# A change to a kernel

A Trainium2 kernel in raw Bass. Each change is traced through the code before it is run; then its result is given, and at the end why.

## The inputs

From the reference program:

~~~python
kernel_name = 'mk_xattn_seq_d2_seqx_r4_9bab84'
~~~

The reference program's inputs, by name, type and shape:

~~~text
x: float32 [8, 256, 256]
ctx_768: float32 [8, 77, 192]
mask_BxS2_if1: int32 [8, 77]
L0_xattn_ln1_g: float32 [4, 256]
L0_xattn_ln1_b: float32 [4, 256]
L0_xattn_w_qkv: float32 [4, 256, 3072]
L0_xattn_w_sa_o: float32 [4, 1024, 256]
L0_xattn_b_sa_o: float32 [4, 256]
L0_xattn_ln2_g: float32 [4, 256]
L0_xattn_ln2_b: float32 [4, 256]
L0_xattn_w_q: float32 [4, 256, 1024]
L0_xattn_w_kv: float32 [4, 192, 2048]
L0_xattn_w_ca_o: float32 [4, 1024, 256]
L0_xattn_b_ca_o: float32 [4, 256]
L0_xattn_ln3_g: float32 [4, 256]
L0_xattn_ln3_b: float32 [4, 256]
L0_xattn_w_ff1: float32 [4, 256, 1024]
L0_xattn_b_ff1: float32 [4, 1024]
L0_xattn_w_ff2: float32 [4, 1024, 256]
L0_xattn_b_ff2: float32 [4, 256]
L1_xattn_Wq: float32 [256, 2048]
L1_xattn_Wk: float32 [192, 2048]
L1_xattn_Wv: float32 [192, 2048]
L1_xattn_Wo: float32 [2048, 256]
L1_xattn_gamma: float32 [256]
L1_xattn_beta: float32 [256]
~~~

## The kernel

This version passes the check below. Parts that the changes do not touch are left out, as marked.

~~~python
from contextlib import ExitStack
import concourse.bass as bass
from concourse import mybir
F32 = mybir.dt.float32
F32R = mybir.dt.float32r
I32 = mybir.dt.int32
ALU = mybir.AluOpType
ACT = mybir.ActivationFunctionType
AX = mybir.AxisListType
P = 128
L = 4
B = 8
S = 256
C = 256
H = 16
D = 64
KC = 77
KP = 78
HF = 8
EPS = 1e-5
SCALE = D ** -0.5
SCALE_F = 256 ** -0.5
NPAIR = H // 2
CH = 1024
NA_LOW, NB, NC, NA_HIGH = 4, 8, 4, 4
PER_LAYER = NA_LOW + NB + NC + NA_HIGH
NSTREAM = NA_HIGH + L * PER_LAYER
NCHUNK = NSTREAM + 12
CW = B * KP
QK_USES = NPAIR * B
LAYER_USES = 2 * QK_USES + B
# ... lines 32 to 38 stand in the diff
K_REST = {(0, 1): 2, (0, 3): 3, (0, 7): 1, (1, 1): 4, (1, 3): 5, (1, 7): 6, (2, 1): 7}
K_LAST = 7
def b_bank_uses():
    n, of = 3, {"near": 1, ("k", 0): 2}
    for b in range(B):
        for p in range(NPAIR):
            if p % 2 == 0:
                of["v", b, p // 2] = n
                n += 1
            if (b, p) in K_REST:
                of["k", K_REST[b, p]] = n
                n += 1
            if p == 5:
                of["ln", b] = n
                n += 1
    return of, n - 1
B_USE_OF, B_VUSES = b_bank_uses()
LAYER_VUSES = A_VUSES * B + B_VUSES
O_AT = 0
QK_AT = [4 * CH, 6 * CH, 7 * CH, 3 * CH]
V_AT = [5 * CH, 5 * CH + 512, 2 * CH, 2 * CH + 512]
LOW_ORDER = [0, 2, 3, 1]
LOW_HI = ({0: (0, 1), 5: (6, 7)}, {})
LOW_HI_END = ({1: (2, 3), 3: (4, 5)}, {0: (2, 3), 2: (4, 5), 4: (6, 7)})
LOW_LO = ({2: (2,), 4: (4,)}, {1: (2,), 3: (4,), 5: (6,)})
LOW_LO_END = ({0: (0, 1), 2: (3,), 4: (5,), 5: (6, 7)}, {1: (3,), 3: (5,), 5: (7,)})
A_PIECES = {0: (0,), 1: (1,), 3: (2,), 4: (3,)}
A_PIECES_FIRST = {7: (1,)}
A_PIECES_FIRST_END = {6: (0,), 7: (2, 3)}
def build(nc, x, ctx_t, mask, wts, par, rows, rows_f, out):
    with ExitStack() as ctx:
        def sb(name, shape, dt=F32):
            return ctx.enter_context(nc.sbuf_tensor(name, shape, dt))
        def sem(name):
            return ctx.enter_context(nc.semaphore(name))
        w0h, w0l = sb("w0h", [P, 8 * CH], F32R), sb("w0l", [P, 8 * CH], F32R)
        w1h, w1l = sb("w1h", [P, 8 * CH], F32R), sb("w1l", [P, 8 * CH], F32R)
        staged = sb("staged", [P, CH])
        xres = sb("xres", [P, B + 1, 2, C])
        norm = sb("norm", [P, 2, C])
        htr = norm
        hTh, hTl = sb("hTh", [P, 2, S], F32R), sb("hTl", [P, 2, S], F32R)
        prob = sb("prob", [P, 2, 512])
        with nc.sbuf_tensor("landed", [P, 6 * CH], F32) as landed:
            pass
        qkh, qkl = sb("qkh", [P, 2, 512], F32R), sb("qkl", [P, 2, 512], F32R)
        vhl = sb("vhl", [P, 2, 2, 4, 128], F32R)
        pth, ptl = sb("pth", [P, 2, 512], F32R), sb("ptl", [P, 2, 512], F32R)
        part = sb("part", [P, S])
        otr = sb("otr", [P, 2, S])
        oth, otl = sb("oth", [P, 2, S], F32R), sb("otl", [P, 2, S], F32R)
        cTh, cTl = sb("cTh", [P, 2, CW], F32R), sb("cTl", [P, 2, CW], F32R)
        kbk = sb("kbk", [P, 2, 4 * KP], F32R)
        brow = sb("brow", [P, 3, C])
        pk = sb("pk", [P, 16])
        pn = sb("pn", [P, 4])
        ident = sb("ident", [P, P])
        stats = sb("stats", [P, 2, 6])
        mv = sb("mv", [P, 2, 2])
        vare = sb("vare", [P, 2])
        rstd = sb("rstd", [P, 2])
        half = sb("half", [P, 2])
        ones = sb("ones", [P, 1])
        eps = sb("eps", [P, 1])
        pace = sb("pace", [P, 1])
        warm = sb("warm", [P, 1])
        nmax = sb("nmax", [P, 2, 4])
        nbias = sb("nbias", [P, 2, 4])
        psums = sb("psums", [P, 2, 4])
        rsum = sb("rsum", [P, 2, 4])
        sc = [ctx.enter_context(nc.psum_tensor(f"sc{i}", [P, 512], F32)) for i in range(2)]
        pt = [ctx.enter_context(nc.psum_tensor(f"pt{i}", [P, 512], F32)) for i in range(2)]
        pv = [ctx.enter_context(nc.psum_tensor(f"pv{i}", [P, 512], F32)) for i in range(2)]
        pj = ctx.enter_context(nc.psum_tensor("pj", [P, 512], F32))
        po = ctx.enter_context(nc.psum_tensor("po", [P, 512], F32))
        def f(ap):
            return ap.bitcast(F32)
        x_in = sem("x_in")
        par_in = sem("par_in")
        pn_in = sem("pn_in")
# ... lines 119 to 153 left out
        a_pv = sem("a_pv")
        a_pc = sem("a_pc")
        a_ot = sem("a_ot")
# ... lines 157 to 264 left out
        def ln_rstd(pool, n):
            pool.wait_ge(ln_mv, n + 1)
            pool.tensor_tensor(vare[:, :], mv[:, :, 1], eps[:, :].to_broadcast([P, 2]), ALU.add).then_inc(ln_ve, 1)
# ... lines 268 to 276 left out
        def ln_turn(pe, use, n, bank=pj, full=pj_full, free=pj_free):
# ... lines 278 to 284 left out
        def ln_raw(dve, st, use, bank=pj, full=pj_full, hi=pj_hi, free=pj_free):
            dve.wait_ge(full, use)
            gb = pk[:, (st - 1) * 4:st * 4] if st else pn[:, :]
            for c in range(2):
                dve.tensor_scalar(htr[:, c, :], bank[:, c * S:(c + 1) * S], gb[:, c:c + 1],
                                  gb[:, 2 + c:3 + c], ALU.mult, ALU.add).then_inc((hi, free)[c], 1)
# ... lines 291 to 296 left out
        def ln_hi(act, use, free=pj_free):
# ... lines 298 to 333 left out
                last.then_inc(w_lo, 1)
        def high_half(i):
            at = 4 * CH + i * 512
            return staged[:, i % 2 * 512:i % 2 * 512 + 512], cols(W0, at, at + 512)
        def high_hi(act, l, i):
            src, (hi, lo) = high_half(i)
            if i % 2 == 0:
                act.wait_ge(stg_in, (l * PER_LAYER + PER_LAYER + i // 2 - 2) * 16)
            act.activation(hi, src, ACT.Copy).then_inc(w_hi, 1)
        def high_lo(pool, l, i):
            src, (hi, lo) = high_half(i)
            pool.wait_ge(w_hi, (l * PER_LAYER + PER_LAYER) * 2 + i + 1)
            last = pool.tensor_tensor(lo, src, f(hi), ALU.subtract)
            if i % 2:
                last.then_inc(w_lo, 1)
        def low_half(i):
            at = LOW_ORDER[i // 2] * CH + i % 2 * 512
            return staged[:, i % 2 * 512:i % 2 * 512 + 512], cols(W0, at, at + 512)
        def low_hi(act, l, i):
            src, (hi, lo) = low_half(i)
            if i % 2 == 0:
                act.wait_ge(stg_in, (l * PER_LAYER + NA_HIGH + i // 2 - 2) * 16)
            act.activation(hi, src, ACT.Copy).then_inc(w_hi, 1)
        def low_lo(pool, l, i):
            src, (hi, lo) = low_half(i)
            pool.wait_ge(w_hi, (l * PER_LAYER + NA_HIGH) * 2 + i + 1)
            last = pool.tensor_tensor(lo, src, f(hi), ALU.subtract)
            if i % 2:
                last.then_inc(w_lo, 1)
        def a_qk_pe(pe, i, use, ln):
            pe.wait_ge(pj_free, use - 1 + GIVEN)
            pe.wait_ge(ln_hT, ln + GIVEN)
            at = QK_AT[i // 2] + (i % 2) * 512
            for qk in range(2):
                for c in range(2):
                    w = at + qk * 256 + c * P
                    last = mm3(pe, pj[:, qk * S:(qk + 1) * S], cols(W0, w, w + P),
                               (hTh[:, c, :], hTl[:, c, :]), c == 0, c == 1)
            last.then_inc(pj_full, 1)
        def a_qk_act(act, i, use):
            act.wait_ge(pj_full, use)
            act.activation(qkh[:, i % 2, 0:S], pj[:, 0:S], ACT.Copy, scale=SCALE)
            act.activation(qkh[:, i % 2, S:2 * S], pj[:, S:2 * S], ACT.Copy).then_inc(pj_hi, 1)
        def a_qk_dve(dve, i, use):
            dve.wait_ge(pj_hi, use)
            dve.scalar_tensor_tensor(qkl[:, i % 2, 0:S], pj[:, 0:S], SCALE, f(qkh[:, i % 2, 0:S]),
                                     ALU.mult, ALU.subtract)
            dve.tensor_tensor(qkl[:, i % 2, S:2 * S], pj[:, S:2 * S], f(qkh[:, i % 2, S:2 * S]), ALU.subtract)\
                .then_inc(pj_free, 1)
        def a_v_pe(pe, v, use, ln):
            i, tile = v
            pe.wait_ge(v_free, use - 1 + GIVEN)
            pe.wait_ge(ln_hT, ln + GIVEN)
            for kt in ((0, 1) if tile is None else (tile,)):
                for c in range(2):
                    w = V_AT[i] + c * 256
                    last = mm3(pe, vb[:, kt * 256:(kt + 1) * 256],
                               (hTh[:, c, kt * P:(kt + 1) * P], hTl[:, c, kt * P:(kt + 1) * P]),
                               cols(W0, w, w + 256), c == 0, c == 1)
            last.then_inc(v_full, 1)
        def v_parts(v):
            i, tile = v
            if tile is None:
                return (vhl[:, i % 2, :, :, 0:D], vhl[:, i % 2, :, :, D:2 * D],
                        vb[:, :].rearrange("p (k h d) -> p k h d", k=2, h=4))
            return (vhl[:, i % 2, tile, :, 0:D], vhl[:, i % 2, tile, :, D:2 * D],
                    vb[:, tile * 256:(tile + 1) * 256].rearrange("p (h d) -> p h d", h=4))
        def a_v_act(act, v, use):
            hi, lo, src = v_parts(v)
            act.wait_ge(v_full, use)
            act.activation(hi, src, ACT.Copy).then_inc(v_hi, 1)
        def a_v_dve(dve, v, use):
            hi, lo, src = v_parts(v)
            dve.wait_ge(v_hi, use)
            dve.tensor_tensor(lo, src, f(hi), ALU.subtract).then_inc(v_free, 1)
        def a_slot_pe(pe, a, s, mode, b0=None, c1=None):
            new, old = mode != "tail", (lambda k: s - k >= 0 or mode != "first")
            at = lambda k: old(k) and (new or s - k < 0)
            N = lambda k, j: a.heads + (s - k) * 2 + j + 1
            def out_of(k, j):
# ... lines 414 to 424 stand in the diff
                    v = vhl[:, (p // 2) % 2, kt, (p % 2) * 2 + j, :]
                    pe.matmul(o, v, pth[:, j, kt * S:(kt + 1) * S], start=kt == 0, stop=False)
                    last = pe.matmul(o, v, ptl[:, j, kt * S:(kt + 1) * S], start=False, stop=kt == 1)
                last.then_inc(a_pv, 1)
            def turn(j, k=1):
                pe.wait_ge(a_nm, N(k, j))
                if old(k + 1):
                    pe.wait_ge(a_pl, N(k + 1, j))
                for kt in range(2):
                    for q in range(2):
# ... lines 435 to 441 stand in the diff
                if old(1):
                    pe.wait_ge(a_ex, N(1, 1))
                elif a.l:
                    pe.wait_ge(c_gl, a.past)
                for q in range(2):
                    qs, ks = slice(q * P, (q + 1) * P), slice(S, 2 * S)
                    for n, (w, m) in enumerate(((qkh, qkh), (qkl, qkh), (qkh, qkl))):
                        for j in range(2):
                            r = slice(D * j, D * j + D)
                            last = pe.matmul(sc[j][:, q * S:(q + 1) * S], w[r, s % 2, qs], m[r, s % 2, ks],
                                             start=n == 0, stop=n == 2)
                            if q == 1 and n == 2:
                                last.then_inc(a_sc, 1)
            if c1:
                c_slot_pe(pe, c1, 2, "tail")
            if new and s == A_LN:
                ln_turn(pe, a.vuses + A_LN_USE, a.lns + 1, vb, v_full, v_free)
            if mode == "last" and s == 7:
                b_qk_pe(pe, 0, a.uses + NPAIR, a.lns + 2, 1)
            elif new:
                a_qk_pe(pe, (s + 1) % NPAIR, a.uses + s + 1, a.lns + (2 if s == 7 else 1))
            if b0:
                b_scores_pe(pe, b0, 0, "first")
# ... lines 465 to 471 stand in the diff
                if p == 4 and mode == "first":
                    pe.wait_ge(w_lo, a.l * PER_LAYER + NA_HIGH + 4)
                if p == 0 and mode != "first":
                    pe.wait_ge(a_xr, a.t)
                elif p == 0 and a.l:
                    pe.wait_ge(b_xr, a.l * B)
                for q in range(2):
                    qs = slice(q * P, (q + 1) * P)
                    w = O_AT + p * 256
                    last = mm3(pe, po[:, q * C:(q + 1) * C], (oth[:, p % 2, qs], otl[:, p % 2, qs]),
                               cols(W0, w, w + 256), p == 0 and q == 0, p == NPAIR - 1, lint=True)
                last.then_inc(a_op, 1)
            if new and s in A_V and not (s == 7 and mode == "last"):
                a_v_pe(pe, A_V[s], a.vuses + A_VNTH[s], a.lns + (2 if s == 7 else 1))
            if mode == "last" and s == 6:
                pe.wait_ge(w_lo, a.l * PER_LAYER + NA_HIGH + NA_LOW + NB)
                if a.l == 0:
                    pe.wait_ge(setup_g, 5)
                k_part_pe(pe, 0, a.vuses + A_VNTH[7], 0, KN)
            if mode == "last" and s == 7:
# ... lines 492 to 500 stand in the diff
            at = lambda k: old(k) and (new or s - k < 0)
            N = lambda k, j: a.heads + (s - k) * 2 + j + 1
            def hi(j):
                act.wait_ge(a_tp, N(1, j))
                if old(2):
                    act.wait_ge(a_pv, N(2, j))
                elif a.l:
# ... lines 508 to 514 stand in the diff
                act.wait_ge(a_mx, N(0, j))
                if old(1):
                    act.wait_ge(a_tp, N(1, j))
                elif a.l:
                    act.wait_ge(c_gw, a.past)
                for q in range(2):
                    last = act.activation(prob[:, j, q * S:(q + 1) * S], sc[j][:, q * S:(q + 1) * S], ACT.Exp,
                                          bias=nmax[:, j, q:q + 1], accum_out=psums[:, j, q:q + 1])
                last.then_inc(a_ex, 1)
            if at(1):
                hi(0)
            if new:
                exp(0)
            if b0:
                b_exp_act(act, b0, 0, "first")
            if mode == "first" and s == 2:
                act.wait_ge(par_in, a.l * 32 + 32)
                act.wait_ge(pn_in, a.l * 16 + 16)
            if new and s == A_LN:
# ... lines 534 to 540 stand in the diff
            if mode == "last" and s == 7:
                act.wait_ge(a_sc, a.heads + 2 * s)
                b_qk_act(act, 0, a.uses + NPAIR, 1)
            elif new:
                if old(1):
                    act.wait_ge(a_sc, a.heads + 2 * s)
                a_qk_act(act, (s + 1) % NPAIR, a.uses + s + 1)
            if b0:
                act.wait_ge(a_sc, a.heads)
                b_qk_act(act, 1, b0.uses + 1, 2)
            if new and s == 6:
                ln_hi(act, a.vuses + A_LN_USE, v_free)
            if new:
                exp(1)
            if new and s in A_V and not (s == 7 and mode == "last"):
                if old(2):
                    act.wait_ge(a_pv, N(2, 1))
                a_v_act(act, A_V[s], a.vuses + A_VNTH[s])
            if mode == "last" and s >= 6:
                act.wait_ge(a_pv, N(2, 1))
            if mode == "last" and s == 6:
                k_part_act(act, 0, a.vuses + A_VNTH[7], 0, KN)
            if mode == "last" and s == 7:
                k_part_act(act, 0, a.vuses + A_VNTH[7] + 1)
            if b0:
# ... lines 566 to 571 stand in the diff
                    low_hi(act, a.l, i)
        def a_slot_dve(dve, a, s, mode, b, b0=None):
            new, old = mode != "tail", (lambda k: s - k >= 0 or mode != "first")
            at = lambda k: old(k) and (new or s - k < 0)
            N = lambda k, j: a.heads + (s - k) * 2 + j + 1
            def top(j):
                dve.wait_ge(a_sc, N(0, j))
                dve.tensor_reduce(nmax[:, j, 0:2], sc[j][:, :].rearrange("p (q k) -> p q k", q=2), AX.X, ALU.max,
                                  negate=True).then_inc(a_mx, 1)
            def inverse(j):
                dve.wait_ge(a_ex, N(0, j))
                dve.reciprocal(rsum[:, j, 0:2], psums[:, j, 0:2]).then_inc(a_rc, 1)
            def lo(j):
                dve.wait_ge(a_ph, N(1, j))
# ... lines 586 to 592 stand in the diff
                    dve.wait_ge(b_ol, a.past)
                r = slice(D * j, D * j + D)
                dve.tensor_tensor(otr[r, p % 2, :], pv[0][r, j * S:(j + 1) * S], part[r, :], ALU.add)\
# ... lines 596 to 601 stand in the diff
                b_top_dve(dve, b0, 0)
            if at(1):
                lo(0)
            if b0:
                b_inverse_dve(dve, b0, 0)
            if new:
                top(1)
            if s == 0 and mode == "first" and a.l:
                residual(dve, c_f2, a.past, c_xr, B - 1, a.l * 24, pv[0])
            if new:
                inverse(0)
            if s == 2 and mode != "first":
                residual(dve, a_op, a.pairs, a_xr, b - 1, a.biases)
            if mode == "first" and s == 1 and a.l == 0:
                dve.wait_ge(x_next, 16)
            if mode == "first" and s == 7 and a.l == 0:
                dve.wait_ge(x_rest, 16)
            if new and s == 1:
                ln_stats(dve, following(b, mode), a.lns + 1)
            if new and s == 3:
# ... lines 622 to 628 stand in the diff
                a_qk_dve(dve, (s + 1) % NPAIR, a.uses + s + 1)
            if b0:
                b_qk_dve(dve, 1, b0.uses + 1, 2)
            if new:
                inverse(1)
            if new and s in A_V and not (s == 7 and mode == "last"):
                a_v_dve(dve, A_V[s], a.vuses + A_VNTH[s])
            if mode == "last" and s == 6:
# ... lines 637 to 644 stand in the diff
            dve.tensor_tensor(xs(b), bank[:, :].rearrange("p (q c) -> p q c", q=2), xs(b), ALU.add)\
                .then_inc(done, 1)
        def add_bias(pool, b, st):
            bias = brow[:, st:st + 1, :].to_broadcast([P, 2, C])
            pool.tensor_tensor(xs(b), xs(b), bias, ALU.add).then_inc(xb, 1)
        def pair_hi(pool, out_sem, count_out, hi_sem, m):
            pool.wait_ge(out_sem, count_out)
            pool.tensor_tensor(oth[:, m, :], otr[:, m, :], ones[:, :].to_broadcast([P, S]), ALU.mult)\
                .then_inc(hi_sem, 1)
        def pair_lo(pool, hi_sem, lo_sem, count, m):
            pool.wait_ge(hi_sem, count)
            pool.tensor_tensor(otl[:, m, :], otr[:, m, :], f(oth[:, m, :]), ALU.subtract)\
                .then_inc(lo_sem, 1)
        def a_slot_pool(pool, a, s, mode, b, l):
            new, old = mode != "tail", (lambda k: s - k >= 0 or mode != "first")
            at = lambda k: old(k) and (new or s - k < 0)
            N = lambda k, j: a.heads + (s - k) * 2 + j + 1
            def over_sum(j):
                v = prob[:, j, :].rearrange("p (q k) -> p q k", q=2)
                pool.wait_ge(a_rc, N(0, j))
                pool.tensor_tensor(v, v, rsum[:, j, 0:2].unsqueeze(2).to_broadcast([P, 2, S]),
                                   ALU.mult).then_inc(a_nm, 1)
            if new:
                over_sum(0)
                if mode == "first":
                    for i in LOW_LO[l > 0].get(s, ()):
                        low_lo(pool, l, i)
                for i in (A_PIECES_FIRST if mode == "first" else A_PIECES).get(s, ()):
                    split_piece(pool, W1, b * CH, l * PER_LAYER + b + NA_HIGH + NA_LOW, i)
                if s == 2:
                    ln_rstd(pool, a.lns + 1)
                if s == 5:
                    if mode == "first":
                        pool.wait_ge(par_in, a.l * 32 + 32)
                    pool.wait_ge(ln_nm, a.lns + 1)
                    add_bias(pool, b, 0)
                if s == 6:
                    ln_lo(pool, a.lns + 1)
                over_sum(1)
            if at(1):
                g = a.pairs + (s - 1)
                if old(3):
                    pool.wait_ge(a_op, g - 1)
                elif l:
                    pool.wait_ge(b_op, l * QK_USES)
                pair_hi(pool, a_ot, N(1, 1), a_oh, (s - 1) % 2)
                pair_lo(pool, a_oh, a_ol, g + 1, (s - 1) % 2)
            if mode == "first":
                for i in LOW_LO_END[l > 0].get(s, ()):
                    low_lo(pool, l, i)
                for i in A_PIECES_FIRST_END.get(s, ()):
                    split_piece(pool, W1, b * CH, l * PER_LAYER + b + NA_HIGH + NA_LOW, i)
        BQ, BK, BV, BO = 0, 2 * CH, 4 * CH, 6 * CH
        KN = K_NEAR * KP
        def k_store(p):
            reg, at = ((w0h, 4 * CH + p * 2 * CW) if p < 3 else (w0l, 4 * CH + (p - 3) * 2 * CW) if p < 6
                       else ((w1h, w1l)[p - 6], BK))
            return reg[:, at:at + 2 * CW].rearrange("p (t n) -> p t n", t=2)
        cbh = qkh[:, :, S:S + KP]
        cbl = qkl[:, :, S:S + KP]
        def k_product(pe, o, p, a, b):
            w = BK + p * 256
            mm3(pe, o, cols(W1, w, w + P), (cTh[:, 0, a:b], cTl[:, 0, a:b]), True, False)
            return mm2_rest(pe, o, cols(W1, w + P, w + 2 * P), (cTh[:, 1, a:b], None), True, "moving")
        def b_qk_pe(pe, i, use, ln, near=None):
            pe.wait_ge(pj_free, use - 1 + GIVEN)
            pe.wait_ge(ln_hT, ln + GIVEN)
            if near is not None:
                k_product(pe, pj[:, S:S + KN], near, 0, KN)
            for c in range(2):
                w = BQ + i * 256 + c * P
                last = mm3(pe, pj[:, 0:S], cols(W1, w, w + P), (hTh[:, c, :], hTl[:, c, :]), c == 0, c == 1)
            last.then_inc(pj_full, 1)
        def b_qk_act(act, i, use, near=None):
            act.wait_ge(pj_full, use)
            if near is not None:
                act.activation(k_store(near)[:, 0, 0:KN], pj[:, S:S + KN], ACT.Copy)
            act.activation(qkh[:, i % 2, 0:S], pj[:, 0:S], ACT.Copy, scale=SCALE).then_inc(pj_hi, 1)
        def b_qk_dve(dve, i, use, near=None):
            dve.wait_ge(pj_hi, use)
# ... lines 725 to 730 left out
        def k_part_pe(pe, i, use, a=KN, b=CW):
            pe.wait_ge(v_free, use - 1 + GIVEN)
            k_product(pe, vb[:, 0:b - a], i, a, b).then_inc(v_full, 1)
        def k_part_act(act, i, use, a=KN, b=CW):
            act.wait_ge(v_full, use)
            act.activation(k_store(i)[:, 0, a:b], vb[:, 0:b - a], ACT.Copy).then_inc(v_hi, 1)
        def k_part_dve(dve, i, use, a=KN, b=CW):
# ... lines 738 to 742 left out
        def k_fetch(sp, l, b, p):
# ... lines 744 to 747 left out
            elif b == 0:
# ... lines 749 to 774 left out
        def b_turn_pe(pe, a, p, mode):
            new, old = mode != "tail", (lambda k: p - k >= 0 or mode != "first")
# ... lines 777 to 805 left out
        def b_out_pe(pe, a, p, mode):
            new, old = mode != "tail", (lambda k: p - k >= 0 or mode != "first")
            N = lambda k: a.pairs + (p - k) + 1
            if old(3) and (new or p - 3 < 0):
# ... lines 810 to 815 left out
                else:
                    pe.wait_ge(a_ot, a.own * 2)
# ... lines 818 to 823 left out
        def b_proj_pe(pe, a, p, mode):
            new, old = mode != "tail", (lambda k: p - k >= 0 or mode != "first")
            N = lambda k: a.pairs + (p - k) + 1
            if old(5) and (new or p - 5 < 0):
# ... lines 828 to 831 left out
                elif pp == 0:
# ... lines 833 to 870 left out
        def b_slot_act(act, a, p, mode):
            new, old = mode != "tail", (lambda k: p - k >= 0 or mode != "first")
            N = lambda k: a.pairs + (p - k) + 1
            if old(2) and (new or p - 2 < 0):
# ... lines 875 to 878 left out
                else:
                    act.wait_ge(a_pv, a.own * 2)
# ... lines 881 to 897 left out
            if new and p % 2 == 0:
                if old(3):
                    act.wait_ge(b_pv, N(3))
                else:
                    act.wait_ge(a_pv, a.own * 2)
# ... lines 903 to 915 left out
        def b_slot_dve(dve, a, p, mode, b):
            new, old = mode != "tail", (lambda k: p - k >= 0 or mode != "first")
# ... lines 918 to 939 left out
            if old(3) and (new or p - 3 < 0):
# ... lines 941 to 946 left out
                for j in range(2):
                    r = slice(D * j, D * j + D)
                    dve.tensor_tensor(otr[r, n, :], pv[0][r, j * S:(j + 1) * S], part[r, :], ALU.add)\
# ... lines 950 to 963 left out
        def b_slot_pool(pool, a, p, mode, b, l):
            new, old = mode != "tail", (lambda k: p - k >= 0 or mode != "first")
# ... lines 966 to 990 left out
        def c_slot_pe(pe, a, m, mode, b0=None):
            new, old = mode != "tail", (lambda k: m - k >= 0 or mode != "first")
            N = lambda k: a.pairs + (m - k) + 1
            def project():
# ... lines 995 to 998 left out
                elif mm_ == 0:
# ... lines 1000 to 1009 left out
            if b0:
                b_turn_pe(pe, b0, m, "tail")
            if new:
# ... lines 1013 to 1015 left out
                elif m < 2:
# ... lines 1017 to 1024 left out
            if b0:
                b_out_pe(pe, b0, m, "tail")
            if projects and m > 0:
                project()
            if b0:
                b_proj_pe(pe, b0, m, "tail")
            if new and m == 4:
                ln_turn(pe, a.uses + 1, a.lns + 1)
        def c_slot_act(act, a, m, mode):
            new = mode != "tail"
# ... lines 1035 to 1065 left out
        def c_slot_dve(dve, a, m, mode, b):
            if m == 3 and mode != "first":
                residual(dve, c_f2, a.pairs, c_xr, b - 1, a.biases, pv[0])
            if mode != "tail":
# ... lines 1070 to 1093 left out
        def batches(eng, stage, l, slot, begin=0):
            def at(b):
                return At(eng, l, b, stage)
            a = at(0)
            for i in range(begin, 8):
                slot(a, i, "first", 0)
            with eng.Fori(1, B - 1) as b:
                a = at(b)
                for i in range(8):
                    slot(a, i, "steady", b)
            a = at(B - 1)
# ... lines 1105 to 1153 left out
        def chunk_dst(i):
            j = (i - 4) // 2
            at = i * CH if i < 4 else (j * CH if i % 2 == 0 else 4096 + j * CH)
            return cols(W0, at, at + CH)
# ... lines 1158 to 1162 left out
        def halves(eng, before, slot):
            for hb in range(2):
# ... lines 1165 to 1171 left out
                for k in range(4):
                    slot(4 * hb + 4, 4, k, "tail")
        def final_pe(pe):
            def turn(t):
                pe.wait_ge(f_xc, t + 1)
                for c in range(2):
                    for q in range(2):
                        last = pe.transpose(pj[:, c * S + q * P:c * S + (q + 1) * P],
                                            norm[:, q, c * P:(c + 1) * P], ident[:, :])
                last.then_inc(f_tt, 1)
            turn(0)
# ... lines 1183 to 1210 left out
            def slot(t, b4, k, mode):
                new, old = mode != "tail", (lambda j: k - j >= 0 or mode != "first")
# ... lines 1213 to 1259 left out
                if new and k == 2:
                    pe.wait_ge(f_tl, t + 1)
                    turn(t + 1)
            halves(pe, before, slot)
        def final_act(act):
# ... lines 1265 to 1282 left out
            def slot(t, b4, k, mode):
                new, old = mode != "tail", (lambda j: k - j >= 0 or mode != "first")
# ... lines 1285 to 1308 left out
        def final_dve(dve):
# ... lines 1310 to 1334 left out
            def slot(t, b4, k, mode):
                new, old = mode != "tail", (lambda j: k - j >= 0 or mode != "first")
# ... lines 1337 to 1349 left out
                if new:
# ... lines 1351 to 1356 left out
                    dve.tensor_tensor(v, sc[m][:, 0:KOH].rearrange("p (h k) -> p h k", h=4)[:, :, 0:KC],
                                      bias, ALU.add).then_inc(f_mb, 1)
# ... lines 1359 to 1363 left out
                if k == 2 and mode != "first":
                    dve.wait_ge(f_op, t * 4)
                    dve.tensor_tensor(xs(t - 1), po[:, :].rearrange("p (q c) -> p q c", q=2), xs(t - 1), ALU.add)\
# ... lines 1367 to 1394 left out
                if k == 3 and mode != "first":
                    dve.wait_ge(ln_rs, t + 24 * L + 1)
                    dve.wait_ge(f_xn, t)
                    for q in range(2):
                        last = dve.scalar_tensor_tensor(yout[:, q, :], yout[:, q, :], rstd[:, q:q + 1],
                                                        GB[:, 1, :], ALU.mult, ALU.add)
                    last.then_inc(f_y, 1)
            halves(dve, before, slot)
        def final_pool(pool):
            def slot(t, b4, k, mode):
                new, old = mode != "tail", (lambda j: k - j >= 0 or mode != "first")
# ... lines 1406 to 1448 left out
        def _(pe):
# ... lines 1450 to 1455 left out
            for l in range(L):
# ... lines 1457 to 1465 left out
                a_slot_pe(pe, a, 0, "tail", b0)
                b_slot_pe(pe, b0, 1, "first", 0)
                a_slot_pe(pe, a, 1, "tail")
# ... lines 1469 to 1474 left out
                a = At(pe, l, B, 2)
                c_slot_pe(pe, a, 0, "tail")
                if l + 1 < L:
                    pe.wait_ge(w_lo, (l + 1) * PER_LAYER + NA_HIGH)
                    a_qk_pe(pe, 0, a.uses + 1, a.lns + 1)
                c_slot_pe(pe, a, 1, "tail")
                if l + 1 < L:
                    a_v_pe(pe, A_V[7], a.vuses, a.lns + 1)
                else:
                    c_slot_pe(pe, a, 2, "tail")
            barrier(pe, 1)
            final_pe(pe)
        @block.scalar
        def _(act):
            def params(l):
                act.dma_start(pk[:, :], par[l, :, 4:20])\
                    .then_inc(par_in, 16)
                act.dma_start(brow[:, :, :], rows[l, :, :].rearrange("r c -> (r c)")
                              .partition_broadcast(P).rearrange("p (r c) -> p r c", r=3))\
                    .then_inc(par_in, 16)
            act.dma_start(pn[:, :], par[0, :, 0:4]).then_inc(pn_in, 16)
            act.wait_ge(setup_v, 3)
            act.activation(warm[:, :], eps[:, :], ACT.Exp)
            ln_hi(act, 1, v_free)
            for k in (1, 2, 3):
                act.wait_ge(first_in[k - 1], 16)
                if k == 1:
                    act.wait_ge(w_hi, 2)
                act.activation(first_dst(k)[0], landing[(None, 6, 7, 0)[k]], ACT.Copy).then_inc(w_hi, 2)
            a_qk_act(act, 0, 1)
            a_v_act(act, A_V[7], 2)
            act.wait_ge(setup_g, 4)
            act.activation(cTh[64:P, 1, :], f(cTl[64:P, 1, :]), ACT.Copy).then_inc(setup_g, 1)
            for l in range(L):
                if l:
                    act.wait_ge(xb, 24 * l)
                    act.wait_ge(c_gl, l * QK_USES)
                params(l)
                batches(act, 0, l, lambda a, s, mode, b: a_slot_act(act, a, s, mode))
                act.dma_start(pn[:, :], par[l + 1, :, 0:4]).then_inc(pn_in, 16)
                a, b0 = At(act, l, B, 0), At(act, l, 0, 1)
                a_slot_act(act, a, 0, "tail", b0)
                b_batches(act, 1, l, lambda a, p, mode, b: b_slot_act(act, a, p, mode), 1)
                a, c0 = At(act, l, B, 1), At(act, l, 0, 2)
                for m in range(3):
                    b_slot_act(act, a, m, "tail")
                    c_slot_act(act, c0, m, "first")
                b_batches(act, 2, l, lambda a, m, mode, b: c_slot_act(act, a, m, mode), 3)
                act.activation(warm[:, :], eps[:, :], ACT.Exp)
                if l + 1 < L:
                    a = At(act, l, B, 2)
                    a_qk_act(act, 0, a.uses + 1)
                    a_v_act(act, A_V[7], a.vuses)
            barrier(act, 1)
            final_act(act)
        @block.vector
        def _(dve):
            dve.sem_inc(pj_free, GIVEN)
            dve.sem_inc(v_free, GIVEN)
            dve.sem_inc(ln_hT, GIVEN)
            dve.memset(half[:, :], -0.5).then_inc(setup_v, 1)
            dve.memset(ones[:, :], 1.0).then_inc(setup_v, 1)
            dve.memset(eps[:, :], EPS).then_inc(setup_v, 1)
            dve.memset(f(kbk[:, :, :]), 0.0).then_inc(setup_v, 1)
            dve.wait_ge(x_in, 16)
            dve.wait_ge(setup_v, 4)
            ln_stats(dve, 0, 0)
            dve.wait_ge(stg_in, 16)
            hi, lo = first_dst(0)
            dve.tensor_copy(hi, staged[:, :]).then_inc(w_hi, 2)
            ln_apply(dve, 0, 0)
            dve.wait_ge(w_hi, 2)
            dve.tensor_tensor(lo, staged[:, :], f(hi), ALU.subtract).then_inc(w_lo, 1)
            dve.wait_ge(pn_in, 16)
            ln_raw(dve, 0, 1, vb, v_full, v_hi, v_free)
            ln_lo(dve, 0)
            dve.wait_ge(w_hi, 4)
            dve.tensor_tensor(first_dst(1)[1], landing[6], f(first_dst(1)[0]), ALU.subtract).then_inc(w_lo, 1)
            a_qk_dve(dve, 0, 1)
            for l in range(L):
# ... lines 1555 to 1560 stand in the diff
                b_batches(dve, 1, l, lambda a, p, mode, b: b_slot_dve(dve, a, p, mode, b), 3)
                a, c0 = At(dve, l, B, 1), At(dve, l, 0, 2)
                for m in range(3):
                    b_slot_dve(dve, a, m, "tail", B)
                    for i in ((), (0,), (1, 2))[m]:
                        c_copy_dve(dve, c0, i, "first")
                    c_norm_dve(dve, c0, m, "first", 0)
                for m in (3, 4):
                    c_slot_dve(dve, c0, m, "first", 0)
                b_slot_dve(dve, a, 5, "tail", B)
                b_batches(dve, 2, l, lambda a, m, mode, b: c_slot_dve(dve, a, m, mode, b), 5)
                a = At(dve, l, B, 2)
                if l + 1 < L:
                    a_qk_dve(dve, 0, a.uses + 1)
                else:
                    c_slot_dve(dve, a, 3, "tail", B)
            barrier(dve, 1)
            final_dve(dve)
        @block.gpsimd
        def _(pool):
            pool.memset(ident[:, :], 0.0).then_inc(setup_g, 1)
            pool.wait_ge(setup_g, 1)
            pool.affine_select(out=ident[:, :], in_=ident[:, :], compare_op=ALU.not_equal, fill=1.0, base=0,
                               pattern=[[-1, P]], channel_multiplier=1).then_inc(setup_g, 1)
            ln_rstd(pool, 0)
            pool.wait_ge(ctx_in, 32)
            for e, raw in enumerate((ctx_raw0, ctx_raw1)):
                last = pool.tensor_scalar(cTh[:, e, :], raw, 1.0, 1.0, ALU.mult, ALU.mult)
            last.then_inc(setup_g, 1)
            pool.wait_ge(setup_g, 3)
            for e, raw in enumerate((ctx_raw0, ctx_raw1)):
                last = pool.tensor_tensor(cTl[:, e, :], raw, f(cTh[:, e, :]), ALU.subtract)
            last.then_inc(setup_g, 1)
            pool.wait_ge(w_lo, 2)
            for k in (2, 3):
                pool.wait_ge(w_hi, 2 * k + 2)
                hi, lo = first_dst(k)
                pool.tensor_tensor(lo, landing[(None, 6, 7, 0)[k]], f(hi), ALU.subtract).then_inc(w_lo, 1)
            for l in range(L):
                batches(pool, 0, l, lambda a, s, mode, b: a_slot_pool(pool, a, s, mode, b, l))
                a, b0 = At(pool, l, B, 0), At(pool, l, 0, 1)
                a_slot_pool(pool, a, 0, "tail", B, l)
                b_batches(pool, 1, l, lambda a, p, mode, b: b_slot_pool(pool, a, p, mode, b, l), 0)
                a, c0 = At(pool, l, B, 1), At(pool, l, 0, 2)
                for m in range(4):
                    b_slot_pool(pool, a, m, "tail", B, l)
                    for i in ((), (0,), (1, 2), (3,))[m]:
                        c_rest_pool(pool, c0, i)
                    if m == 2:
                        ln_rstd(pool, c0.lns + 1)
                b_batches(pool, 2, l, lambda a, m, mode, b: c_slot_pool(pool, a, m, mode, b), 4)
            barrier(pool, 1)
            final_pool(pool)
def _chunks(v):
    import numpy as np
    def tiles(w, n):
        if w.shape[0] == 192:
            w = np.concatenate([w, w[128:]])
        r = w.shape[0] // 128
        return w.reshape(r, 128, -1, n).transpose(1, 0, 2, 3)
    def a_chunks(l):
        w = v["L0_xattn_w_qkv"][l]
        q, k, vv = w[:, 0:1024], w[:, 1024:2048], w[:, 2048:3072]
        qk = np.stack([tiles(q, 128), tiles(k, 128)], axis=0).transpose(1, 3, 0, 2, 4)
        vg = tiles(vv, 256).transpose(0, 2, 1, 3)
        o = tiles(v["L0_xattn_w_sa_o"][l], 256)
        o = o.reshape(128, 2, 1024)
        qk = qk.reshape(128, 4, 1024)
        vg = vg.reshape(128, 2, 1024)
        low = [o[:, 0], vg[:, 1], qk[:, 3], o[:, 1]]
        high = [qk[:, 0], vg[:, 0], qk[:, 1], qk[:, 2]]
        return low, high
    def b_chunks(l):
        w = v["L0_xattn_w_kv"][l]
        q = tiles(v["L0_xattn_w_q"][l], 128).transpose(0, 2, 1, 3).reshape(128, 2, 1024)
        k = tiles(w[:, 0:1024], 128).transpose(0, 2, 1, 3).reshape(128, 2, 1024)
        vv = tiles(w[:, 1024:2048], 256).transpose(0, 2, 1, 3).reshape(128, 2, 1024)
        o = tiles(v["L0_xattn_w_ca_o"][l], 256).reshape(128, 2, 1024)
        return [t[:, i] for t in (q, k, vv, o) for i in range(2)]
    def c_chunks(l):
# ... lines 1641 to 1686 left out
~~~

## The check

Each version is built for the chip and then run in the instruction-level simulator with its race detector on. The run must end, and the outputs must be finite and agree with the reference within bounds. A version can fail by a data race, a semaphore race, a deadlock, NaN or inf, wrong values, a read of memory that it has not written, or a refusal by the build. The simulator fills memory that was never written with NaN and refuses most reads of bytes that still belong to an earlier tile. The race detector takes semaphore waits and drains, with what follows from them, as order. Queue order serves between TensorE's matmuls and transposes, except in the row-tile case below; on another engine it does not order a compute instruction's write after an earlier compute instruction's read, whatever the distance. It also counts as data races, when nothing orders them, two engines on one PSUM bank and 32-partition quadrant, reads included; two matmuls from different row tiles of one tiling mode into one bank and quadrant; and two Pool instructions in which different Q7 cores both read or both write the same 16 partitions, the cores being counted from each operand's start partition. A wait on an engine's compute instruction covers its earlier compute instructions. Most reads of SBUF or PSUM bytes last written under another tensor's name are refused, padding included.

## Change 1, to the kernel above

~~~diff
--- before.py
+++ after.py
@@ -32,7 +32,6 @@
 A_V = {0: (0, 1), 1: (1, 0), 2: (1, 1), 3: (2, None), 5: (3, None), 7: (0, 0)}
 A_VNTH = {0: 1, 1: 2, 2: 3, 3: 4, 5: 6, 7: 7}
 A_LN, A_LN_USE = 4, 5
-A_TURN_EARLY = (4, 6)
 A_V_DONE = [1, 3, 4, 6]
 A_VUSES = 7
 K_NEAR = 3
@@ -414,11 +413,9 @@
                 p = (s - k) % NPAIR
                 pe.wait_ge(a_pl, N(k, j))
                 pe.wait_ge(v_free, a.vuses + A_V_DONE[p // 2] - (A_VUSES if s < k else 0) + GIVEN)
-                if j == 1:
-                    pe.wait_ge(a_ot, N(k, 0))
-                elif old(k + 1):
+                if j == 0 and old(k + 1):
                     pe.wait_ge(a_ot, N(k + 1, 1))
-                elif a.l:
+                elif j == 0 and a.l:
                     pe.wait_ge(c_xr, a.l * B)
                 o = pv[0][:, j * S:(j + 1) * S]
                 for kt in range(2):
@@ -435,7 +432,7 @@
                         last = pe.transpose(pt[j][:, kt * S + q * P:kt * S + (q + 1) * P],
                                             prob[:, j, q * S + kt * P:q * S + (kt + 1) * P], ident[:, :])
                 last.then_inc(a_tp, 1)
-            if at(1) and s - 1 not in A_TURN_EARLY:
+            if at(1):
                 turn(0)
             if new:
                 pe.wait_ge(pj_free, a.uses + s + GIVEN)
@@ -465,7 +462,6 @@
                 b_qk_pe(pe, 1, b0.uses + 1, b0.lns + 1, 2)
             if at(1):
                 turn(1)
-                out_of(1, 0)
             if at(2):
                 p = (s - 2) % NPAIR
                 pe.wait_ge(a_ol, a.pairs + (s - 2) + 1)
@@ -492,9 +488,8 @@
                 k_part_pe(pe, 0, a.vuses + A_VNTH[7] + 1)
             if b0:
                 b_v_pe(pe, 0, b0.vuses + B_USE_OF["v", 0, 0], 0)
-            if new and s in A_TURN_EARLY:
-                turn(0, 0)
             if at(1):
+                out_of(1, 0)
                 out_of(1, 1)
         def a_slot_act(act, a, s, mode, b0=None):
             new, old = mode != "tail", (lambda k: s - k >= 0 or mode != "first")
@@ -508,7 +503,7 @@
                     act.wait_ge(c_f2, a.past)
                 act.activation(pth[:, j, :], pt[j][:, :], ACT.Copy).then_inc(a_ph, 1)
             def halves_meet(k, j):
-                act.wait_ge(a_pv, N(k, j))
+                act.wait_ge(a_pv, N(k, 1))
                 src, dst = (slice(D, P), slice(0, D)) if j == 0 else (slice(0, D), slice(D, P))
                 act.activation(part[dst, :], pv[0][src, j * S:(j + 1) * S], ACT.Copy).then_inc(a_pc, 1)
             def exp(j):
@@ -534,7 +529,6 @@
                 ln_raw_act(act, 1 if mode == "last" else 0, a.vuses + A_LN_USE)
             if at(1):
                 hi(1)
-                halves_meet(1, 0)
             if mode == "first":
                 for i in LOW_HI[a.l > 0].get(s, ()):
                     low_hi(act, a.l, i)
@@ -566,6 +560,7 @@
                 act.wait_ge(a_pv, a.heads - 4)
                 b_v_act(act, 0, b0.vuses + B_USE_OF["v", 0, 0])
             if at(1):
+                halves_meet(1, 0)
                 halves_meet(1, 1)
             if mode == "first":
                 for i in LOW_HI_END[a.l > 0].get(s, ()):
@@ -586,7 +581,7 @@
                 dve.tensor_tensor(ptl[:, j, :], pt[j][:, :], f(pth[:, j, :]), ALU.subtract).then_inc(a_pl, 1)
             def add(k, j):
                 p = (s - k) % NPAIR
-                dve.wait_ge(a_pc, N(k, j))
+                dve.wait_ge(a_pc, N(k, 1))
                 if j == 0 and old(k + 2):
                     dve.wait_ge(a_ol, a.pairs + (s - k) - 1)
                 elif j == 0 and a.l:
@@ -596,6 +591,9 @@
                     .then_inc(a_ot, 1)
             if new and s == 0 and mode == "first":
                 a_v_dve(dve, A_V[7], a.vuses)
+            if at(2):
+                add(2, 0)
+                add(2, 1)
             if new:
                 top(0)
             if b0:
@@ -622,7 +620,6 @@
                 ln_apply(dve, following(b, mode), a.lns + 1)
             if at(1):
                 lo(1)
-                add(1, 0)
             if mode == "last" and s == 7:
                 b_qk_dve(dve, 0, a.uses + NPAIR, 1)
             elif new:
@@ -637,8 +634,6 @@
                 k_part_dve(dve, 0, a.vuses + A_VNTH[7], 0, KN)
             if mode == "last" and s == 7:
                 k_part_dve(dve, 0, a.vuses + A_VNTH[7] + 1)
-            if at(1):
-                add(1, 1)
         def residual(dve, full, count, done, b, xbs, bank=po):
             dve.wait_ge(full, count)
             dve.wait_ge(xb, xbs)
@@ -1555,6 +1550,7 @@
                 batches(dve, 0, l, lambda a, s, mode, b: a_slot_dve(dve, a, s, mode, b))
                 a, b0 = At(dve, l, B, 0), At(dve, l, 0, 1)
                 a_slot_dve(dve, a, 0, "tail", B, b0)
+                a_slot_dve(dve, a, 1, "tail", B)
                 for p in (1, 2):
                     b_slot_dve(dve, b0, p, "first", 0)
                 a_slot_dve(dve, a, 2, "tail", B)
~~~

### Trace

1. Hunks in order.
- `A_TURN_EARLY` is deleted.
- PE `out_of`: the `a_ot` wait now applies only to j == 0, and the j == 1 wait on `a_ot` N(k,0) goes (bank `pv[0]`).
- PE `turn(0)` runs at the head of every `at(1)` slot, and the early `turn(0, 0)` goes (`pt[0]`, `prob`, `a_tp`).
- PE `out_of(1, 0)` moves to the slot end, before `out_of(1, 1)`.
- ACT `halves_meet` waits for `a_pv` N(k,1), and its j = 0 call moves to the slot end (`part`, `a_pc`).
- DVE `add` waits for `a_pc` N(k,1). Both adds leave slot s and become `add(2, 0)`, `add(2, 1)` at the head of slot s+1 (`otr`, `a_ot`).
- DVE main gains `a_slot_dve(dve, a, 1, "tail", B)`.

2. Are the adds counted once per pair?
- First mode: slots 0 and 1 have old(2) false. Slot 2 adds pair 0 with N(2,0) = heads+1 and N(2,1) = heads+2. Slot 7 adds pair 5.
- Steady slot 0: p = (0-2)%8 = 6, N = heads-3 and heads-2. Slot 1: p = 7, N = heads-1 and heads. Slot 2: pair 0.
- Last mode is the same through slot 7 (pair 5). Tail slot 0: `at(2)` holds as -2 < 0, giving pair 6. Tail slot 1: -1 < 0, giving pair 7. Tail slot 2: 0 < 0 is false, so nothing.
- Each pair appears once, and the new tail call supplies the one that would be missing.

3. Does the new tail slot 1 call run anything else on DVE? `new` is false, b0 is None, `at(1)` needs 0 < 0, and the residual needs s == 2. The mode tests printed name first or last. Only the adds run.

4. Can PE overwrite `pv[0]` while it is still read? PE slot s, pair s-1, j = 0 waits for `a_ot` >= N(2,1), which is pair s-2's second add. DVE increments that at the head of its slot s. That add waited for `a_pc` N(2,1), so both ACT copies of pair s-2 are finished too. The j = 1 matmuls follow on the same PE queue. For the first pair of a later layer, `elif j == 0 and a.l` keeps the `c_xr` wait. In layer 0, pair 0 has no printed predecessor in the bank. The write is ordered.

5. The j = 1 group starts with `start=kt == 0` in the bank that holds the unread j = 0 result. The PSUM page of the Trainium skill says a first matmul clears written bits across the bank and quadrants but leaves data. The j = 0 group has already issued `stop=kt == 1`, and no later matmul accumulates into its columns. Its values stay.

6. Can two engines meet in bank `pv[0]`?
- ACT versus PE: both copies wait for `a_pv` N(k,1), after the j = 1 matmuls. The next PE write is held by `a_ot`.
- DVE versus ACT: `add(k, 0)` waits for `a_pc` N(k,1), so ACT's second copy has completed before DVE reads. Had it kept N(k,0), the removal of the PE alternation would have exposed this; the new count closes it.

7. `part` is a single buffer. ACT's write for pair s-1 follows `a_pv` N(1,1), which follows PE's wait for `a_ot` N(2,1), meaning both adds of pair s-2 have read `part`. The DVE reads of the new contents wait for `a_pc` N(k,1). Both directions are covered.

8. `otr[:, p % 2]`: add for pair q = s-2 waits `a_ol` >= pairs+q-1, i.e. pair q-2's `pair_lo`, which read the same half. old(4) in first mode is true from slot 4 (pair 2), and pairs 0 and 1 take the `b_ol` branch when a.l. At tail slot 1, q = -1 gives pairs-2, the count of pair 5 of the last batch. Correct. Pool's `pair_hi` reads after `a_ot` N(1,1), both adds.

9. Does the late add form a cycle with Pool? Pool slot s ends waiting for pair s-1, added at DVE slot s+1's head. That needs ACT slot s end, then PE slot s end. PE slot s end needs pair s-2's `a_ot` (DVE slot s head), `a_pl` N(1,1) (DVE slot s) and `a_ol` of pair s-2 (Pool slot s-1 end, fed by DVE slot s head). None needs Pool slot s's end. Between the old place of `add(1, 1)` and its new place DVE issues nothing, so that add has barely moved. The one that moved is j = 0, and nothing printed between `lo(1)` and the slot end waits for its `a_ot` or `a_pc`.

10. Weight staging in the first batch, layer 0: ACT slot 5 mid `low_hi(6,7)` needs chunk 3, presumably held for Pool `low_lo(5)` at slot 4's end. That follows pair 3's `a_ot`, DVE slot 5 head, fed by ACT slot 4's `halves_meet`. It lies before ACT slot 5, so no loop. ACT slot 3's end `low_hi(4,5)` needs `low_lo(3)` at Pool slot 2's end, from DVE slot 3's head and ACT slot 2. Layers above 0: slot 2's end (4,5) needs Pool slot 1's end, from DVE slot 2's head and ACT slot 1. All resolve. The SP lines are left out.

11. The turns: `turn(0)` at slots 5 and 7 waits `a_nm` N(1,0) and `a_pl` N(2,0), so `prob` is normalised and `pt[0]` has been read. `a_tp` still rises in head order, turn(0) then turn(1). ACT `exp(0)` overwrites `prob` only after `a_tp` N(1,0). PE reaches that turn without needing slot s's exp, so there is no cycle.

12. `pth`, `ptl` and `vhl` are now read later by `out_of(1, 0)`. `hi(0)` waits `a_pv` N(2,0), and `lo(0)` waits `a_ph` behind it. `a_v_act` waits N(2,1): at s = 3 that is pair 1 before group 2 reuses half 0, at s = 5 pair 3, at s = 7 pair 5, at s = 1 pair 7. Each is the last reader of its half.

13. Handover to stage B: PE tail slot 0 ends with pair 7, waiting for pair 6's adds at DVE tail slot 0's head. ACT copies pair 7 at its slot's end, and DVE tail slot 1 adds it before `b_slot_dve` 1. `b_v_act` already stood before `halves_meet(1, 1)`, so a DVE consumer placed after pair 7's adds sees the same order. Stage B's first output waits `a_ot` a.own * 2, which the new call reaches. No deadlock follows.

14. Weighing: no operand shape or engine changes, each semaphore keeps one incrementing engine, and no fault was found. The riskiest access is DVE reading `pv[0]` and `part` after both heads are batched. It is closed by `dve.wait_ge(a_pc, N(k, 1))` with `pe.wait_ge(a_ot, N(k + 1, 1))`. The forecast is a pass, with residual doubt in the omitted stage B lines.

Verdict before the run: it passes the check (chance of passing: 94 in 100).

### Result

The version passed the check. It also gave the right result on a Trainium2 chip.

## Why change 1 passed

A near version failed with a data race:

~~~text
PsumBankConflict: PSUM bank conflict (core 0): DVE READ(pv0) and the earlier Activation READ(pv0) both use PSUM bank 4, partitions 0-31, and nothing orders them: the earlier instruction is Activation instruction #32 and engine DVE is only synchronized with Activation instructions through #31.
Prior Instruction I-24308 : ACT Activation wait:S[a_pv]>=2 out=[dt.float32@part_set+16384:[[256, 64], [1, 256]]] in=[dt.float32@pv0_set+256:[[512, 64], [1, 256]], 0, 1, 0] func=ActivationFunctionType.Copy  update:S[a_pc]++1
[cut]
~~~

From that version to this one:

~~~diff
--- before.py
+++ after.py
@@ -582,5 +582,5 @@
             def add(k, j):
                 p = (s - k) % NPAIR
-                dve.wait_ge(a_pc, N(k, j))
+                dve.wait_ge(a_pc, N(k, 1))
                 if j == 0 and old(k + 2):
                     dve.wait_ge(a_ol, a.pairs + (s - k) - 1)
~~~

The rule comes from the check: two engines on one PSUM bank and 32-partition quadrant, reads included, conflict unless something orders them. The PSUM page of the Trainium skill makes it a hardware error too.

After the change PE runs `out_of(1, 0)` and `out_of(1, 1)` together. ACT copies both halves from `pv[0]` after `act.wait_ge(a_pv, N(k, 1))`. Without the new count, `add(2, 0)` could read the same bank on DVE while ACT's second copy is still reading it. The columns differ but the bank and quadrants are shared. `dve.wait_ge(a_pc, N(k, 1))` makes DVE wait for both copies. PE's next write into the bank is held by `pe.wait_ge(a_ot, N(k + 1, 1))`, the second add of the previous pair.

The near version has `N(k, j)`, so for j = 0 in the first pair DVE waits for 1, not 2. The message shows ACT's j = 1 copy: `S[a_pv]>=2`, input at `pv0_set+256`. DVE is synchronized only through instruction #31, the copy is #32, and bank 4, partitions 0-31 are shared. The DVE read is likely `add(2, 0)`.

Before the change, `pe.wait_ge(a_ot, N(k, 0))` held the j = 1 matmuls until the j = 0 add was done, so ACT's second copy came later and `N(k, j)` was enough.

The trace in hindsight. The forecast was right. Step 6 decided it: it names the exposure left by `N(k, 0)` and closes it with the new count, as the near run shows.

Step 14 is false at "each semaphore keeps one incrementing engine". In the printed lines `setup_g` is incremented by Pool and ACT, `w_hi` by DVE and ACT, `w_lo` by DVE and Pool. The semaphores this change touches, `a_pv`, `a_pc`, `a_ot` and `a_tp`, do have one each in the printed lines.

Step 10 guessed with "presumably" how staging is held, and step 13 leaned on stage B lines left out. The pass and the chip result settle both doubts for this version.

To carry over. When a change removes an alternation between halves that share one PSUM bank, check that each reader on another engine waits for the last access of all halves, not just its own half.
